# A change to a kernel

A Trainium2 kernel in raw Bass. Each change is traced through the code before it is run; then its result is given, and at the end why.

## The inputs

From the reference program:

~~~python
kernel_name = 'mk_adj_preln_d4_adj_r2_fb45a6'
~~~

The reference program's inputs, by name, type and shape:

~~~text
x: float32 [8, 1024, 128]
adj: int32 [8, 1024, 1024]
L0_gnn_W: float32 [256, 128]
L0_gnn_b: float32 [128]
L1_gnn_W_msg: float32 [128, 128]
L1_gnn_W_upd: float32 [128, 128]
L1_gnn_bias: float32 [128]
L2_gnn_W: float32 [128, 128]
L2_gnn_a: float32 [1, 256]
L3_gnn_W: float32 [128, 128]
L3_gnn_a: float32 [1, 256]
~~~

## The kernel

This version passes the check below. Parts that the changes do not touch are left out, as marked.

~~~python
from contextlib import ExitStack
import numpy as np
import concourse.bass as bass
from concourse import mybir
DT = mybir.dt
ALU = mybir.AluOpType
ACT = mybir.ActivationFunctionType
AX = mybir.AxisListType
B, N, C = 8, 1024, 128
# ... lines 10 to 21 stand in the diff
CODE = 128
HALF = N // 2
SLOPE = 0.2
EPS = 1e-5
# ... lines 26 to 32 stand in the diff
    x_v = x.rearrange("b (t p) c -> b p t c", p=P)
    out_v = out.rearrange("b (t p) c -> b p t c", p=P)
    adj_v = adj.rearrange("b (t p) m -> b p t m", p=P)
    table = [nc.dram_tensor(f"h0_table{i}", [ROWS, C], f32, kind="Internal").ap() for i in range(2)]
    ctx = ExitStack()
    with ctx:
        def sb(name, shape, dt=f32):
            return ctx.enter_context(nc.sbuf_tensor(name, shape, dt))
# ... lines 41 to 44 left out
        ident = sb("ident", [P, P])
        ident16 = sb("ident16", [P, P], f16)
        mask_pos = sb("mask_pos", [P, P], bf16)
        mask_neg = sb("mask_neg", [P, P], bf16)
# ... lines 49 to 64 stand in the diff
        adj_s = sb("adj_s", [P, T, N], f16)
        adj_l = sb("adj_l", [P, 4, N], f16)
        adj_t = [sb(f"adj_t{i}", [P, T, N], f16) for i in range(2)]
# ... lines 68 to 79 stand in the diff
        one_hot = [sb(f"one_hot{i}", [P, T, HALF], f16) for i in range(2)]
        h0_hi, h0_lo = sb("h0_hi", [P, T, C], f16), sb("h0_lo", [P, T, C], f16)
        picked = sb("picked", [P, N])
        ones16 = sb("ones16", [P, P], f16)
        upper = sb("upper", [P, P], f16)
# ... lines 85 to 88 left out
        e_s = [sb(f"e_s{i}", [P, T, HALF]) for i in range(2)]
        e_two = sb("e_two", [P, 2, HALF])
        rel = e_two[:, :, :].rearrange("p a n -> p (a n)")
# ... lines 92 to 114 stand in the diff
        t0 = sb("t0", [P, T])
        var = sb("var", [P, T])
        degsum = [sb(f"degsum{i}", [P, T]) for i in range(2)]
# ... lines 118 to 124 left out
        row = sb("row", [P, N], bf16)
        least = sb("least", [P, 1])
# ... lines 127 to 133 stand in the diff
        ps_t = [ps(f"ps_t{i}", [P, N], f16) for i in range(2)]
        ps_zb = ps_z[0:6, 1, :].bitcast(bf16)
# ... lines 136 to 138 left out
        s_wt = sem("s_wt")
        s_wc = sem("s_wc")
        s_wsd = sem("s_wsd")
        s_wsc = sem("s_wsc")
        s_zero = sem("s_zero")
        s_xl = sem("s_xl")
        s_xs = sem("s_xs")
        s_adj = sem("s_adj")
        s_lead = [sem(f"s_lead{i}") for i in range(2)]
        s_lt = sem("s_lt")
        s_at = sem("s_at")
        s_code = sem("s_code")
        s_codes = sem("s_codes")
        s_coded = sem("s_coded")
        s_h0d = sem("s_h0d")
# ... lines 154 to 156 left out
        s_upto = sem("s_upto")
        s_cnt = sem("s_cnt")
        s_rank = sem("s_rank")
        s_hot = sem("s_hot")
        s_pick = sem("s_pick")
        s_picked = sem("s_picked")
        s_gate = sem("s_gate")
        s_h0 = sem("s_h0")
        s_tab = sem("s_tab")
# ... lines 166 to 171 left out
        s_p0 = sem("s_p0")
# ... lines 173 to 182 left out
        s_mask = sem("s_mask")
# ... lines 184 to 190 left out
        s_peak = sem("s_peak")
# ... lines 192 to 194 left out
        s_o = sem("s_o")
# ... lines 196 to 198 left out
        s_mean, s_meanc = sem("s_mean"), sem("s_meanc")
        s_y = sem("s_y")
        s_out = sem("s_out")
        s_chain = sem("s_chain")
        block = ctx.enter_context(nc.Block())
        units = iter(range(2 * RANKS))
        UNITS_AT = {}
        for place, n in PLACES.items():
            UNITS_AT[place] = [u for _, u in zip(range(n), units)]
        def over_graphs(eng, lead0, body, last):
            lead0()
            body(0, 0, None)
            with eng.Fori(0, (B - 2) // 2) as k:
                body(2 * k + 1, 1, 2 * k)
                body(2 * k + 2, 0, 2 * k + 1)
            body(B - 1, 1, B - 2)
            last()
# ... lines 216 to 222 stand in the diff
            for dst, src in ((b0_s, b0), (b1_s, b1)):
                sp.dma_start(dst[:, :], src.rearrange("(a c) -> a c", a=1).broadcast_to([P, C])).then_inc(s_w, 16)
# ... lines 225 to 244 stand in the diff
            def lead0():
# ... lines 246 to 266 stand in the diff
        @block.gpsimd
        def _(gp):
            G.iota(part_i[:, :], [[0, P]], base=0, channel_multiplier=1).then_inc(s_iota, 1)
            G.iota(group_i[:, :], [[-CODE, Q]], base=CODE * Q, channel_multiplier=0).then_inc(s_iota, 1)
            G.iota(member_i[:, :], [[-MEM, 32]], base=0, channel_multiplier=1).then_inc(s_iota, 1)
# ... lines 272 to 282 left out
            def gate():
                gp.sem_inc(s_gate, 1)
# ... lines 285 to 296 left out
            def pairs(b, i):
                if not (isinstance(b, int) and b == 0 and i < 2):
                    gp.wait_ge(s_lt, T * b + 2 * i - 2)
                    gate()
# ... lines 301 to 310 stand in the diff
                gp.wait_ge(s_tab, 32 * b + 32)
                gate()
                gp.wait_ge(s_idx, b + 1)
# ... lines 314 to 333 stand in the diff
            A_.activation(w3sd[:, :], ps_d[:, 2:4], ACT.Copy).then_inc(s_wsc, 1)
            def lead_tile(b, par, k):
                if k < T:
                    act.wait_ge(s_lt, T * b + k + 1)
                    A_.activation(adj_t[par][:, :, k * P:(k + 1) * P],
                                  ps_t[k % 2][:, :].rearrange("p (j n) -> p j n", j=T), ACT.Copy).then_inc(s_at, 1)
                if k > 0:
                    act.wait_ge(s_code, T * b + k)
                    if k > 2:
                        act.sem_inc(s_gate, 1)
                        act.wait_ge(s_coded, T * b + k - 2)
                    A_.activation(code_s[(k - 1) % 2][:, :], ps_t[(k - 1) % 2][:, :].bitcast(f32)[:, Q:2 * Q],
                                  ACT.Copy).then_inc(s_codes, 1)
# ... lines 347 to 365 stand in the diff
                A_.activation(h_t[:, :], ps_d[:, :], ACT.Relu).then_inc(s_htc, 1)
            def rows_of(n, value):
                act.wait_ge(s_spt, value)
                A_.activation(row[0:n, :], ps_zb[0:n, :], ACT.Copy).then_inc(s_row, 1)
# ... lines 370 to 373 left out
            def exps(d, layer, half, m):
# ... lines 375 to 382 left out
                A_.activation(e_s[half][:, m, :], ps_z[:, slot if one else 0, :], ACT.Exp, scale=k1,
                              bias=bias1[:, m:m + 1]).then_inc(s_e, 1)
# ... lines 385 to 388 left out
                A_.activation(e_two[:, slot, :], ps_z[:, slot if one else 1, :], ACT.Exp, scale=k2,
                              bias=bias2[:, m:m + 1]).then_inc(s_e, 1)
            def sums(d, layer, half):
                for n in range(T // 2):
                    q = half * (T // 2) + n
                    act.wait_ge(s_o, 16 * d + (layer - 2) * 8 + q + 1)
                    A_.activation(att[:, q, :], ps_d[:, (q % 2) * HALF:(q % 2) * HALF + C + 1], ACT.Copy)\
                      .then_inc(s_oc, 1)
# ... lines 397 to 456 stand in the diff
            def mark(ins):
                ins.then_inc(s_chain, 1)
                done[0] += 1
            def step(ins):
                mark(ins)
                dve.wait_ge(s_chain, done[0])
            def clear():
                dve.wait_ge(s_chain, done[0])
# ... lines 465 to 476 stand in the diff
            mark(V.memset(keep[:, :, 0:1], 0.0))
            mark(V.memset(keep[:, :, 1:K8], 1.0))
            mark(V.tensor_copy(ident16[:, :], ident[:, :]))
            mark(V.tensor_copy(identb[:, :], ident[:, :]))
            mark(V.tensor_scalar(mask_pos[:, :], ident[:, :], MASK_GAIN, None, ALU.mult))
# ... lines 482 to 494 stand in the diff
            def norm(src, dst):
                for t in range(T):
                    mark(V.bn_stats(st[:, t, :], src[:, t, :]))
                dve.wait_ge(s_chain, done[0])
# ... lines 499 to 507 left out
                for t in range(T - 1):
                    mark(V.tensor_scalar(dst[:, t, :], src[:, t, :], mv[:, t, 0:1], y0[:, t:t + 1],
                                         ALU.subtract, ALU.mult))
# ... lines 511 to 531 stand in the diff
                                       ALU.is_gt, ALU.mult).then_inc(s_coded, 1)
                dve.wait_ge(s_coded, T * b + t + 1)
                dve.sem_inc(s_gate, 1)
                for r in range(ROUNDS):
                    step(V.max(top[:, t, 8 * r:8 * r + 8], code[:, :]))
                    if r < ROUNDS - 1:
                        step(V.match_replace(code[:, :], top[:, t, 8 * r:8 * r + 8], code[:, :], 0.0))
            def indices(b, par):
# ... lines 540 to 553 left out
            def pooled(b, t):
                dve.wait_ge(s_rows[t % 2], 16 * SLOTS * (T // 2 * b + t // 2 + 1))
                V.tensor_reduce(pool[:, t, :], rows[t % 2][:, :, :].rearrange("p r c -> p c r"), AX.X, ALU.max)\
                 .then_inc(s_pool, 1)
            def rest_of_h0(b):
# ... lines 559 to 575 stand in the diff
                                None, ALU.is_equal).then_inc(s_hot, 1)
            def first_hot(b, par):
                dve.wait_ge(s_rank, 2 * T * (b + 1))
                hot(b, par, 0)
                hot(b, par, 1)
            def take(b, par, u):
                half = slice(u % 2 * HALF, (u % 2 + 1) * HALF)
                dve.wait_ge(s_pick, 2 * RANKS * b + u + 1)
                if u < 2:
                    V.tensor_copy(picked[:, half], ps_a[:, u % 2, :]).then_inc(s_picked, 1)
                else:
                    V.tensor_tensor(picked[:, half], picked[:, half], ps_a[:, u % 2, :], ALU.max).then_inc(s_picked, 1)
                if u + 2 < 2 * RANKS:
                    hot(b, par, u + 2)
# ... lines 590 to 601 stand in the diff
                dve.wait_ge(s_xs, 16 * d + 16)
                mark(V.scalar_tensor_tensor(x_s[:, :, :], upd[:, :, :], 0.0, x_s[:, :, :], ALU.max, ALU.add))
                dve.wait_ge(s_chain, done[0])
            def normed(d, layer):
                norm(x_s, h).then_inc(s_h, 1)
                dve.wait_ge(s_chain, done[0])
            def message_parts(d):
                dve.wait_ge(s_hi, d + 1)
                V.tensor_tensor(rest[:, :, :], ps_z[:, :, :].rearrange("p a (t c) -> p (a t) c", t=T // 2), hi[:, :, :],
                                ALU.subtract).then_inc(s_rest, 1)
                dve.wait_ge(s_mid, d + 1)
                V.tensor_tensor(lo[:, :, :], rest[:, :, :], mid[:, :, :], ALU.subtract).then_inc(s_lo, 1)
# ... lines 614 to 627 left out
            def parts(col, dst, at):
                step(V.tensor_copy(dst[:, :, at], col))
                step(V.tensor_tensor(left[:, :], col, dst[:, :, at], ALU.subtract))
                step(V.tensor_copy(dst[:, :, at + 1], left[:, :]))
                return V.tensor_tensor(dst[:, :, at + 2], left[:, :], dst[:, :, at + 1], ALU.subtract)
# ... lines 633 to 651 stand in the diff
                    step(V.tensor_scalar(left[:, :], att[:, :, C], 0.0, None, ALU.is_equal))
                    step(V.tensor_tensor(rsum[:, :], att[:, :, C], left[:, :], ALU.add))
# ... lines 654 to 669 left out
            def layer3_peaks(d):
# ... lines 671 to 690 left out
                dve.wait_ge(s_chain, done[0])
                step(parts(ucol[:, :], split6, 0))
                parts(vcol[:, :], split6, 3).then_inc(s_sp, 1)
            def layer3_end(d):
                attended(d, 3)
# ... lines 696 to 702 stand in the diff
                    else:
                        i.then_inc(s_y, 1)
                dve.wait_ge(s_chain, done[0])
# ... lines 706 to 774 stand in the diff
        def _(pe):
            mm = nc.tensor.matmul
# ... lines 777 to 786 stand in the diff
                    last = nc.tensor.transpose(dst(t), src[:, t, :], ident[:, :])
# ... lines 788 to 790 left out
            def to_z(t):
# ... lines 792 to 799 stand in the diff
                    if not (isinstance(b, int) and T * b + k < 2):
                        pe.wait_ge(s_coded, T * b + k - 1)
                    for j in range(T):
                        last = nc.tensor.transpose(ps_t[k % 2][:, j * P:(j + 1) * P],
                                                   adj_l[:, k % 4, j * P:(j + 1) * P], ident16[:, :])
                    last.then_inc(s_lt, 1)
                if k > 0:
                    n = k - 1
                    codes = ps_t[n % 2][:, :].bitcast(f32)
                    pe.wait_ge(s_at, T * b + n + 1)
                    for j in range(T):
                        at = adj_t[par][:, j, n * P:(n + 1) * P]
                        mm(codes[:, 32 * j:32 * j + 32], at, weigh[:, :], start=True, stop=True)
# ... lines 813 to 835 stand in the diff
                    if q == 0:
                        pe.wait_ge(s_hot, 2 * RANKS * b + u + 1)
                        if not (isinstance(b, int) and b == 0 and u < 2):
                            pe.wait_ge(s_picked, 2 * RANKS * b + u - 1)
                    for j in (2 * q, 2 * q + 1):
                        for k, part_k in enumerate((h0_hi, h0_lo)):
                            last = mm(ps_a[:, u % 2, :], part_k[:, j, :], one_hot[u % 2][:, j, :],
# ... lines 843 to 845 left out
            def picks(b, place):
                for u in UNITS_AT[place]:
                    pick(b, u)
            def layer0(d, par):
                pe.wait_ge(s_pool, T * d + T)
                pe.wait_ge(s_h0d, 64 * d + 64)
                transposes(h0_d, to_d)
                transposes(pool, to_z).then_inc(s_pt, 1)
                pe.wait_ge(s_h0t, d + 1)
                pe.wait_ge(s_poolt, d + 1)
                for t in range(T):
                    mm(to_d(t), h_t[:, t * P:(t + 1) * P], w0_s[:, 0, :], start=True, stop=False)
                    last = mm(to_d(t), pool_t[:, t * P:(t + 1) * P], w0_s[:, 1, :], start=False, stop=True)
                last.then_inc(s_p0, 1)
# ... lines 860 to 867 left out
            def layer1_in(d):
                h_transposes(d, 1)
                project(to_z, w1m_s[:, :]).then_inc(s_hm, 1)
                project(to_d, w1u_s[:, :]).then_inc(s_up, 1)
            def layer1(d):
                pe.wait_ge(s_adj, 16 * d + 16)
                pe.wait_ge(s_lo, d + 1)
                for j in range(T):
                    for i in range(T):
                        for k, part_k in enumerate((hi, mid, lo)):
                            last = mm(to_z(j), adj_s[:, i, j * P:(j + 1) * P], part_k[:, i, :],
                                      start=(i == 0 and k == 0), stop=(i == T - 1 and k == 2))
                last.then_inc(s_msg, 1)
# ... lines 881 to 891 left out
            def unit(par, slot, gain, sel, row, half, m):
                at = slice(half * HALF, (half + 1) * HALF)
                mm(ps_z[:, slot, :], sel[:, :], row[:, at], start=True, stop=False)
                mm(ps_z[:, slot, :], gain[:, :], mask[par][:, m, at], start=False, stop=True).then_inc(s_z, 1)
            def sums(d, layer, half, n):
# ... lines 897 to 902 left out
                for m in range(T):
# ... lines 904 to 910 stand in the diff
                for u in range(2 * T):
                    if u >= 2:
# ... lines 913 to 921 stand in the diff
                    sums(d, 2, 1, n)
            def layer3(d, par, b, g):
# ... lines 924 to 926 left out
                for half in range(2):
# ... lines 928 to 933 stand in the diff
                for u in range(2 * T):
# ... lines 935 to 937 left out
                    unit(par, 0, mask_pos, sel_a, row, u // T, u % T)
# ... lines 939 to 948 stand in the diff
                    sums(d, 3, 1, n)
                pe.wait_ge(s_oc, 16 * d + 15)
                for m in range(T):
                    last = mm(ps_d[:, 0:C], inv_n[:, :], vmat[:, m, 0:C], start=(m == 0), stop=(m == T - 1))
# ... lines 953 to 970 stand in the diff
            def body(b, par, d):
                more = not (isinstance(b, int) and b == B - 1)
# ... lines 973 to 979 stand in the diff
                        lead_tile(b + 1, 1 - par, k)
            def lead0():
# ... lines 982 to 999 left out
~~~

## The check

Each version is built for the chip and then run in the instruction-level simulator with its race detector on. The run must end, and the outputs must be finite and agree with the reference within bounds. A version can fail by a data race, a semaphore race, a deadlock, NaN or inf, wrong values, a read of memory that it has not written, or a refusal by the build. The simulator fills memory that was never written with NaN and refuses most reads of bytes that still belong to an earlier tile.

## Change 1, to the kernel above

~~~diff
--- before.py
+++ after.py
@@ -10,12 +10,11 @@
 P = 128
 T = N // P
 S = 25
-SLOTS = 18
+SLOTS = 22
 RANKS = S - SLOTS
 SCALE = 4096.0
 ROUNDS = (SLOTS + 7) // 8
 K8 = 8 * ROUNDS
-SPLIT = 4
 MEM = 4
 Q = N // MEM
 PAT = 2 ** MEM
@@ -26,7 +25,7 @@
 FP8_BIG = 2.0 ** 15
 MASK_GAIN = 2.0 ** 85
 ROWS = Q * PAT + 1
-PLACES = {"norm2": 1, "layer2": 4, "norm3": 1, "peaks": 0, "layer3": 8}
+PLACES = {"norm3": 2, "peaks": 2, "layer3": 2 * RANKS - 4}
 def build(nc, x, adj, w0, b0, w1m, w1u, b1, w2, a2, w3, a3, out):
     f32, f16, bf16, i32, u32, fp8 = DT.float32, DT.float16, DT.bfloat16, DT.int32, DT.uint32, DT.float8e5
     V, A_, G = nc.vector, nc.scalar, nc.gpsimd
@@ -49,16 +48,13 @@
         identb = sb("identb", [P, P], bf16)
         group = sb("group", [P, Q], f16)
         weigh = sb("weigh", [P, 32], f16)
-        weigh_f = sb("weigh_f", [P, 32])
-        first_row = sb("first_row", [P, P], f16)
         keep = sb("keep", [P, T, K8])
         sel_a = sb("sel_a", [P, P], bf16)
         sel_b = sb("sel_b", [P, P], bf16)
         inv_n = sb("inv_n", [P, P])
-        zrow = sb("zrow", [1, C])
         w0_s = sb("w0_s", [P, 2, C])
-        w1m_s, w1u_s, w2_s, w3_s = (sb(n, [P, C]) for n in ("w1m_s", "w1u_s", "w2_s", "w3_s"))
-        w2t, w3t = sb("w2t", [P, C]), sb("w3t", [P, C])
+        w1m_s, w1u_s, w2_s = (sb(n, [P, C]) for n in ("w1m_s", "w1u_s", "w2_s"))
+        w3t = sb("w3t", [P, C])
         a2_s, a3_s = sb("a2_s", [P, 2]), sb("a3_s", [P, 2])
         w2sd, w3sd = sb("w2sd", [P, 2]), sb("w3sd", [P, 2])
         b0_s, b1_s = sb("b0_s", [P, C]), sb("b1_s", [P, C])
@@ -68,12 +64,11 @@
         mask = [sb(f"mask{i}", [P, T, N], fp8) for i in range(2)]
         x_lead = sb("x_lead", [P, T, C])
         x_s = sb("x_s", [P, T, C])
-        subsets0 = sb("subsets0", [P, PAT, C])
+        subsets = sb("subsets", [P, PAT, C])
         code_s = [sb(f"code_s{i}", [P, Q]) for i in range(2)]
         code = sb("code", [P, Q])
         top = sb("top", [P, T, K8])
         topi = sb("topi", [P, T, K8], i32)
-        cum = sb("cum", [P, T, K8])
         idx = [sb(f"idx{i}", [P, T, K8], u32) for i in range(2)]
         rows = [sb(f"rows{i}", [P, SLOTS, C]) for i in range(2)]
         pool = sb("pool", [P, T, C])
@@ -92,23 +87,28 @@
         def in_e(i, k, dt=f32):
             flat = e_s[i][:, :, :].rearrange("p t n -> p (t n)").bitcast(dt)
             return flat[:, k * N:(k + 1) * N].rearrange("p (t c) -> p t c", t=T)
-        subsets = [subsets0[:, :, :], e_s[1][:, 0:2 * N // HALF, :].rearrange("p t n -> p (t n)").rearrange("p (r c) -> p r c", r=PAT)]
         setup = in_e(1, 3).rearrange("p t c -> p (t c)")
+        w3_s = setup[:, 7 * P:8 * P]
+        w2t = in_e(1, 2)[:, 0, :]
+        weigh_f = in_e(1, 2)[:, 1, 0:32]
+        zrow = in_e(1, 2)[0:1, 2, :]
         part, upper_f, member = (setup[:, k * P:(k + 1) * P] for k in range(3))
         part_i, member_i = (setup[:, k * P:(k + 1) * P].bitcast(i32) for k in (3, 4))
         member, member_i = member[:, 0:32], member_i[:, 0:32]
         group_i = setup[:, 5 * P:5 * P + Q].bitcast(i32)
         h0_d = in_e(0, 0)
         h0_r = in_e(0, 2)
-        upto = [in_e(0, 6 + i, f16).rearrange("p t c -> p (t c)") for i in range(2)]
+        upto = [in_e(0, j, f16).rearrange("p t c -> p (t c)") for j in range(T)]
         pool_t = in_e(0, 1).rearrange("p t c -> p (t c)")
         upd = in_e(1, 0)
         rest = in_e(1, 1)
+        mean_s = upd[:, 0, :]
         hi, mid, lo = (in_e(1, k, bf16) for k in (4, 5, 6))
         def in_h(k):
             flat = h[:, :, :].rearrange("p t c -> p (t c)").bitcast(i32)
             return flat[:, k * T * K8:(k + 1) * T * K8].rearrange("p (t k) -> p t k", t=T)
         subset, count, over, less = (in_h(k) for k in range(4))
+        cum = in_h(4).bitcast(f32)
         st = sb("st", [P, T, 6])
         mv = sb("mv", [P, T, 2])
         y0 = sb("y0", [P, T])
@@ -127,7 +127,6 @@
         wmax, zmax, peak, ucol, vcol, empty = (sb(n, [P, T]) for n in
                                                ("wmax", "zmax", "peak", "ucol", "vcol", "empty"))
         rsum = sb("rsum", [P, T])
-        mean_s = sb("mean_s", [P, C])
         ps_d = ps("ps_d", [P, N])
         ps_z = ps("ps_z", [P, 2, HALF])
         ps_a = ps("ps_a", [P, 2, HALF])
@@ -216,7 +215,7 @@
         @block.sync
         def _(sp):
             for dst, src in ((w0_s[:, :, :], w0.rearrange("(k p) c -> p k c", p=P)), (w1m_s[:, :], w1m),
-                             (w1u_s[:, :], w1u), (w2_s[:, :], w2), (w3_s[:, :], w3)):
+                             (w1u_s[:, :], w1u), (w2_s[:, :], w2), (w3_s, w3)):
                 sp.dma_start(dst, src).then_inc(s_w, 16)
             for dst, src in ((a2_s, a2), (a3_s, a3)):
                 sp.dma_start(dst[:, :], src.rearrange("a (k c) -> (a c) k", k=2), allow_slow_non_contiguous=True).then_inc(s_w, 16)
@@ -225,20 +224,17 @@
             def lead(b):
                 sp.wait_ge(s_h0, 2 * b)
                 sp.dma_start(x_lead[:, :, :], x[b].rearrange("(p t) c -> p t c", t=T)).then_inc(s_xl, 16)
-            def put_table(b, par):
-                for g in range(2):
-                    sp.wait_ge(s_h0, 2 * b + g + 1)
-                    sp.dma_start(table[par][0:Q * PAT, :].rearrange("(p g r) c -> g p (r c)", g=2, r=PAT)[g],
-                                 subsets[g]).then_inc(s_tab, 16)
+            def put_table(b, par, g):
+                sp.wait_ge(s_h0, 2 * b + g + 1)
+                sp.dma_start(table[par][0:Q * PAT, :].rearrange("(p g r) c -> g p (r c)", g=2, r=PAT)[g],
+                             subsets[:, :, :]).then_inc(s_tab, 16)
             def h0_back(dst, par, done):
                 single = table[par][0:Q * PAT, :].rearrange("(t a r) c -> r a t c", a=P // MEM, r=PAT)
                 for m in range(MEM):
                     sp.dma_start(dst[m:P:MEM], single[PAT // 2 >> m]).then_inc(done, 16)
-            def dense_in(d, par):
+            def dense_in(d):
                 sp.wait_ge(s_out, 16 * d + 16)
                 sp.dma_start(x_s[:, :, :], x_v[d]).then_inc(s_xs, 16)
-                sp.wait_ge(s_tab, 32 * d + 32)
-                h0_back(h0_d, par, s_h0d)
             def dense_out(d):
                 sp.wait_ge(s_y, d + 1)
                 sp.dma_start(out_v[d], x_s[:, :, :]).then_inc(s_out, 16)
@@ -246,21 +242,33 @@
                 sp.sem_inc(s_out, 16)
                 sp.wait_ge(s_const, 1)
                 for i in range(2):
-                    sp.dma_start(table[i][Q * PAT:ROWS, :], zrow[:, :]).then_inc(s_zero, 16)
+                    sp.dma_start(table[i][Q * PAT:ROWS, :], zrow).then_inc(s_zero, 16)
                 lead(0)
-                put_table(0, 0)
+                put_table(0, 0, 0)
+                put_table(0, 0, 1)
             def body(b, par, d):
+                more = not (isinstance(b, int) and b == B - 1)
+                if more:
+                    lead(b + 1)
                 if d is not None:
-                    dense_in(d, 1 - par)
+                    dense_in(d)
                 sp.wait_ge(s_tab, 32 * b + 32)
+                if not (isinstance(b, int) and b == 0):
+                    sp.wait_ge(s_p0, b)
                 h0_back(h0_r, par, s_h0r)
-                if not (isinstance(b, int) and b == B - 1):
-                    lead(b + 1)
-                    put_table(b + 1, 1 - par)
+                if more:
+                    put_table(b + 1, 1 - par, 0)
+                if d is not None:
+                    sp.wait_ge(s_o, 16 * d + 12)
+                else:
+                    sp.wait_ge(s_cnt, 2 * T * b + 2 * T)
+                h0_back(h0_d, par, s_h0d)
+                if more:
+                    put_table(b + 1, 1 - par, 1)
                 if d is not None:
                     dense_out(d)
             def last():
-                dense_in(B - 1, 1)
+                dense_in(B - 1)
                 dense_out(B - 1)
             over_graphs(sp, lead0, body, last)
             sp.wait_ge(s_out, 16 * B + 16)
@@ -301,10 +309,6 @@
                 load_pair(b, i)
             def body(b, par, d):
                 more = not (isinstance(b, int) and b == B - 1)
-                if d is not None:
-                    gp.wait_ge(s_peak, d)
-                    gate()
-                    gp.dma_start(adj_s[:, :, :], adj_v[d]).then_inc(s_adj, 16)
                 if more:
                     pairs(b + 1, 0)
                     pairs(b + 1, 1)
@@ -314,20 +318,22 @@
                 gate()
                 for t in range(T):
                     gather(b, par, t)
-                    if more and t in (1, 2):
-                        pairs(b + 1, t + 1)
+                    if more and t in (2, 3):
+                        pairs(b + 1, t)
+                    if t == 5:
+                        if d is not None:
+                            gp.wait_ge(s_peak, d + 1)
+                            gate()
+                        gp.dma_start(adj_s[:, :, :], adj_v[b]).then_inc(s_adj, 16)
             def lead0():
                 gp.wait_ge(s_zero, 32)
                 for i in range(4):
                     pairs(0, i)
-            def last():
-                gp.wait_ge(s_peak, B - 1)
-                gp.dma_start(adj_s[:, :, :], adj_v[B - 1]).then_inc(s_adj, 16)
-            over_graphs(gp, lead0, body, last)
+            over_graphs(gp, lead0, body, lambda: None)
         @block.scalar
         def _(act):
             act.wait_ge(s_wt, 2)
-            A_.activation(w2t[:, :], ps_d[:, 0:P], ACT.Copy).then_inc(s_wc, 1)
+            A_.activation(w2t, ps_d[:, 0:P], ACT.Copy).then_inc(s_wc, 1)
             A_.activation(w3t[:, :], ps_d[:, P:2 * P], ACT.Copy).then_inc(s_wc, 1)
             act.wait_ge(s_wsd, 2)
             A_.activation(w2sd[:, :], ps_d[:, 0:2], ACT.Copy).then_inc(s_wsc, 1)
@@ -347,19 +353,19 @@
             def first_part(b, par):
                 act.wait_ge(s_h0r, 64 * b + 64)
                 A_.activation(h0_hi[:, :, :], h0_r, ACT.Copy, scale=SCALE).then_inc(s_h0hi, 1)
-            def ranks(b, par, tiles):
-                for j in tiles:
-                    if j == 0:
-                        act.wait_ge(s_at, T * b + T)
-                        act.sem_inc(s_gate, 1)
-                    A_.activation(mask[par][:, j, :], adj_t[par][:, j, :], ACT.Copy, scale=FP8_BIG, bias=-FP8_BIG,
-                                  saturate=False, accum_out=degsum[par][:, j:j + 1]).then_inc(s_mask, 1)
-                    if j < T - 1:
-                        act.wait_ge(s_upto, (T - 1) * b + j + 1)
+            def masks(b, par):
+                act.wait_ge(s_at, T * b + T)
+                act.sem_inc(s_gate, 1)
+                for m in range(T):
+                    A_.activation(mask[par][:, m, :], adj_t[par][:, m, :], ACT.Copy, scale=FP8_BIG, bias=-FP8_BIG,
+                                  saturate=False, accum_out=degsum[par][:, m:m + 1]).then_inc(s_mask, 1)
+            def ranks(b, par):
+                for j in range(T):
+                    act.wait_ge(s_upto, (T - 1) * b + min(j + 1, T - 1))
                     act.wait_ge(s_mask, T * b + j + 1)
                     for half in range(2):
                         act.wait_ge(s_cnt, 2 * T * b + 2 * j + half + 1)
-                        A_.activation(adj_t[par][:, j, half * HALF:(half + 1) * HALF], ps_t[half][:, :].bitcast(f32),
+                        A_.activation(adj_t[par][:, j, half * HALF:(half + 1) * HALF], ps_a[:, half, :],
                                       ACT.Copy).then_inc(s_rank, 1)
             def relu_t(d, layer):
                 act.wait_ge(s_ht, 3 * d + layer)
@@ -397,60 +403,67 @@
             def attention(d, layer, b, par):
                 for m in range(T):
                     exps(d, layer, 0, m)
-                    if m in (1, 5) and b is not None and (layer == 2 or m < 6):
-                        lead_tile(b, par, (2 if layer == 2 else 6) + m // 4)
+                    if m in (1, 5) and b is not None and layer == 2:
+                        lead_tile(b, par, 3 + m // 4)
                 for m in range(T):
                     exps(d, layer, 1, m)
-                    if b is not None and (m == 1 or m == 5 and layer == 2):
-                        lead_tile(b, par, (4 if layer == 2 else 8) + m // 4)
+                    if m in (1, 5) and b is not None and layer == 2:
+                        lead_tile(b, par, 5 + m // 4)
                     if m % 2 == 1:
                         n = m // 2
                         act.wait_ge(s_o, 16 * d + (layer - 2) * 8 + n + 1)
                         A_.activation(att[:, n, :], ps_d[:, (n % 2) * HALF:(n % 2) * HALF + C + 1], ACT.Copy)\
                           .then_inc(s_oc, 1)
                 sums(d, layer, 1)
-            def dense(d, b, par, g):
-                gpar = None if g is None else (g % 2 if isinstance(g, int) else 1 - par)
+            def dense(d, b, par, g, gpar):
                 act.wait_ge(s_pt, d + 1)
                 A_.activation(h_t[:, :], ps_d[:, :], ACT.Copy).then_inc(s_h0t, 1)
                 if g is not None:
-                    ranks(g, gpar, range(0, SPLIT))
+                    first_part(g, gpar)
+                if b is not None:
+                    lead_tile(b, par, 0)
+                    lead_tile(b, par, 1)
                 relu_t(d, 1)
                 act.wait_ge(s_hm, d + 1)
                 A_.activation(hi[:, :, :], ps_z[:, :, :], ACT.Copy).then_inc(s_hi, 1)
                 act.wait_ge(s_rest, d + 1)
                 A_.activation(mid[:, :, :], rest[:, :, :], ACT.Copy).then_inc(s_mid, 1)
+                if b is not None:
+                    lead_tile(b, par, 2)
                 if g is not None:
-                    ranks(g, gpar, range(SPLIT, T))
-                if b is not None:
-                    lead_tile(b, par, 0)
-                    lead_tile(b, par, 1)
+                    masks(g, gpar)
+                    ranks(g, gpar)
                 relu_t(d, 2)
                 vmats(d, 2)
                 rows_of(3, 3 * d + 1)
                 attention(d, 2, b, par)
+                if b is not None:
+                    lead_tile(b, par, 7)
                 act.wait_ge(s_neg, d + 1)
                 A_.activation(upd[:, :, :], upd[:, :, :], ACT.Exp).then_inc(s_exp, 1)
                 relu_t(d, 3)
                 vmats(d, 3)
                 rows_of(3, 3 * d + 2)
+                if b is not None:
+                    lead_tile(b, par, 8)
                 rows_of(6, 3 * d + 3)
                 attention(d, 3, b, par)
                 act.wait_ge(s_mean, d + 1)
-                A_.activation(mean_s[:, :], ps_d[:, 0:C], ACT.Copy).then_inc(s_meanc, 1)
+                A_.activation(mean_s, ps_d[:, 0:C], ACT.Copy).then_inc(s_meanc, 1)
             def body(b, par, d):
                 more = not (isinstance(b, int) and b == B - 1)
-                first_part(b, par)
                 if d is not None:
-                    dense(d, b + 1 if more else None, 1 - par, b)
+                    dense(d, b + 1 if more else None, 1 - par, b, par)
                 else:
-                    ranks(b, par, range(T))
+                    first_part(b, par)
+                    masks(b, par)
+                    ranks(b, par)
                     for k in range(T + 1):
                         lead_tile(b + 1, 1 - par, k)
             def lead0():
                 for k in range(T + 1):
                     lead_tile(0, 0, k)
-            over_graphs(act, lead0, body, lambda: dense(B - 1, None, None, None))
+            over_graphs(act, lead0, body, lambda: dense(B - 1, None, None, None, None))
         @block.vector
         def _(dve):
             done = [0]
@@ -465,12 +478,11 @@
                 dve.sem_clear(s_chain)
                 done[0] = 0
             dve.wait_ge(s_iota, 8)
-            mark(V.memset(zrow[:, :], 0.0))
+            mark(V.memset(zrow, 0.0))
             mark(V.memset(inv_n[:, :], 1.0 / N))
             mark(V.memset(vmat[:, :, C:C + 1], 1.0))
             mark(V.memset(row[:, :], 0.0))
             mark(V.tensor_copy(part[:, :], part_i[:, :]))
-            mark(V.tensor_copy(group[:, :], group_i[:, :]))
             mark(V.tensor_copy(member[:, :], member_i[:, :]))
             mark(V.tensor_copy(upper[:, :], upper_f[:, :]))
             mark(V.memset(ones16[:, :], 1.0))
@@ -482,13 +494,14 @@
             mark(V.tensor_scalar(mask_neg[:, :], ident[:, :], -MASK_GAIN, None, ALU.mult))
             dve.wait_ge(s_chain, done[0])
             mark(V.tensor_scalar(sel_a[:, :], part[:, :], 3.0, None, ALU.is_lt))
+            mark(V.scalar_tensor_tensor(group[:, :], part[:, :].rearrange("p (a n) -> p a n", a=1).broadcast_to([P, 2, P]), 1.0,
+                                        group_i, ALU.is_lt, ALU.mult))
             step(V.tensor_scalar(sel_b[:, :], part[:, :], 3.0, None, ALU.is_ge))
-            mark(V.tensor_scalar(first_row[:, :], part[:, :], 1.0, None, ALU.is_lt))
-            step(V.tensor_scalar(weigh_f[:, :], member[:, :], 0.0, 24.0, ALU.is_equal, ALU.mult))
+            step(V.tensor_scalar(weigh_f, member[:, :], 0.0, 24.0, ALU.is_equal, ALU.mult))
             for m in range(1, MEM):
                 step(V.tensor_scalar(weigh[:, :], member[:, :], float(m), 16.0 + (PAT // 2 >> m), ALU.is_equal, ALU.mult))
-                step(V.tensor_tensor(weigh_f[:, :], weigh_f[:, :], weigh[:, :], ALU.add))
-            step(V.tensor_copy(weigh[:, :], weigh_f[:, :]))
+                step(V.tensor_tensor(weigh_f, weigh_f, weigh[:, :], ALU.add))
+            step(V.tensor_copy(weigh[:, :], weigh_f))
             step(V.scalar_tensor_tensor(sel_b[:, :], part[:, :], 6.0, sel_b[:, :], ALU.is_lt, ALU.mult))
             V.memset(left[:, :], 0.0).then_inc(s_const, 1)
             dve.wait_ge(s_w, 16 * 9)
@@ -511,21 +524,22 @@
                 t = T - 1
                 return V.tensor_scalar(dst[:, t, :], src[:, t, :], mv[:, t, 0:1], y0[:, t:t + 1],
                                        ALU.subtract, ALU.mult)
-            def lead(b, par):
+            def lead_norm(b):
                 dve.wait_ge(s_xl, 16 * b + 16)
                 step(norm(x_lead, x_lead))
-                if not (isinstance(b, int) and b == 0):
-                    dve.wait_ge(s_tab, 32 * b)
-                for g in range(2):
-                    sub = subsets[g]
-                    mark(V.memset(sub[:, 0, :], 0.0))
-                    for m in range(MEM):
-                        mark(V.tensor_scalar(sub[:, PAT // 2 >> m, :], x_lead[:, MEM * g + m, :], 0.0, None, ALU.max))
-                    dve.wait_ge(s_chain, done[0])
-                    step(V.tensor_tensor(sub[:, 3, :], sub[:, 1, :], sub[:, 2, :], ALU.max))
-                    step(V.tensor_tensor(sub[:, 5:8, :], sub[:, 1:4, :], sub[:, 4:5, :].broadcast_to([P, 3, C]), ALU.max))
-                    V.tensor_tensor(sub[:, 9:16, :], sub[:, 1:8, :], sub[:, 8:9, :].broadcast_to([P, 7, C]), ALU.max)\
-                     .then_inc(s_h0, 1)
+            def lead_subsets(b, g):
+                if g == 1 or not (isinstance(b, int) and b == 0):
+                    dve.wait_ge(s_tab, 32 * b + 16 * g)
+                    dve.sem_inc(s_gate, 1)
+                mark(V.memset(subsets[:, 0, :], 0.0))
+                for m in range(MEM):
+                    mark(V.tensor_scalar(subsets[:, PAT // 2 >> m, :], x_lead[:, MEM * g + m, :], 0.0, None, ALU.max))
+                dve.wait_ge(s_chain, done[0])
+                step(V.tensor_tensor(subsets[:, 3, :], subsets[:, 1, :], subsets[:, 2, :], ALU.max))
+                step(V.tensor_tensor(subsets[:, 5:8, :], subsets[:, 1:4, :], subsets[:, 4:5, :].broadcast_to([P, 3, C]),
+                                     ALU.max))
+                V.tensor_tensor(subsets[:, 9:16, :], subsets[:, 1:8, :], subsets[:, 8:9, :].broadcast_to([P, 7, C]),
+                                ALU.max).then_inc(s_h0, 1)
             def tops(b, t):
                 dve.wait_ge(s_codes, T * b + t + 1)
                 V.scalar_tensor_tensor(code[:, :], ps_t[t % 2][:, :].bitcast(f32)[:, 0:Q], 0.0, code_s[t % 2][:, :],
@@ -559,17 +573,14 @@
                 dve.wait_ge(s_h0hi, b + 1)
                 V.scalar_tensor_tensor(h0_lo[:, :, :], h0_r, SCALE, h0_hi[:, :, :], ALU.mult, ALU.subtract)\
                  .then_inc(s_h0lo, 1)
-            def sums_upto(b, par, tiles):
-                for j in tiles:
+            def sums_upto(b, par):
+                dve.wait_ge(s_at, T * b + T)
+                for j in range(1, T):
                     if j == 1:
-                        dve.wait_ge(s_at, T * b + T)
                         V.tensor_copy(upto[1], adj_t[par][:, 0, :]).then_inc(s_upto, 1)
                     else:
-                        if j > 2:
-                            dve.wait_ge(s_cnt, 2 * T * b + 2 * (j - 1))
                         dve.wait_ge(s_upto, (T - 1) * b + j - 1)
-                        V.tensor_tensor(upto[j % 2], upto[(j - 1) % 2], adj_t[par][:, j - 1, :], ALU.add)\
-                         .then_inc(s_upto, 1)
+                        V.tensor_tensor(upto[j], upto[j - 1], adj_t[par][:, j - 1, :], ALU.add).then_inc(s_upto, 1)
             def hot(b, par, u):
                 rank, half = SLOTS + 1 + u // 2, u % 2
                 V.tensor_scalar(one_hot[u % 2][:, :, :], adj_t[par][:, :, half * HALF:(half + 1) * HALF], rank + 0.5,
@@ -590,12 +601,13 @@
             def takes(b, par, place):
                 for u in UNITS_AT[place]:
                     take(b, par, u)
-            def layer0(d):
+            def layer0_in(d):
                 dve.wait_ge(s_pt, d + 1)
                 dve.sem_inc(s_gate, 1)
                 dve.wait_ge(s_picked, 2 * RANKS * (d + 1))
                 V.scalar_tensor_tensor(pool_t, picked[:, :], 1.0 / SCALE, ps_z[:, :, :].rearrange("p a n -> p (a n)"),
                                        ALU.mult, ALU.max).then_inc(s_poolt, 1)
+            def layer0(d):
                 dve.wait_ge(s_p0, d + 1)
                 step(V.tensor_tensor(upd[:, :, :], ps_d[:, :].rearrange("p (t c) -> p t c", t=T),
                                      b0_s[:, None, :].broadcast_to([P, T, C]), ALU.add))
@@ -633,19 +645,13 @@
             def logits(d, layer):
                 dve.wait_ge(s_pv, 2 * d + layer - 1)
                 step(V.tensor_copy(sd[:, :, :], ps_z[:, 0, 0:2 * T].rearrange("p (t k) -> p t k", k=2)))
-            def combine(d, layer, b, g, par):
+            def combine(d, layer, beside):
                 for u in range(2 * T):
                     half, m = u // T, u % T
                     dve.wait_ge(s_e, 64 * d + (layer - 2) * 32 + 2 * u + 2)
                     V.tensor_tensor(e_s[half][:, m, :], e_s[half][:, m, :], e_two[:, u % 2, :],
                                     ALU.min if layer == 2 else ALU.max).then_inc(s_em, 1)
-                    if b is not None and u % 4 == 1 and (layer == 2 or u < 12):
-                        tops(b, (1 if layer == 2 else 5) + u // 4)
-                    if g is not None:
-                        per = 4 if layer == 2 else 2
-                        at = UNITS_AT[f"layer{layer}"]
-                        if u % per == per - 1 and u // per < len(at):
-                            take(g, par, at[u // per])
+                    beside(u)
             def attended(d, layer):
                 dve.wait_ge(s_oc, 16 * d + (layer - 1) * 8)
                 if layer == 2:
@@ -696,7 +702,7 @@
                 step(V.tensor_tensor(x_s[:, :, :], att[:, :, 0:C], x_s[:, :, :], ALU.add))
                 dve.wait_ge(s_meanc, d + 1)
                 for t in range(T):
-                    i = V.scalar_tensor_tensor(x_s[:, t, :], mean_s[:, :], empty[:, t:t + 1], x_s[:, t, :],
+                    i = V.scalar_tensor_tensor(x_s[:, t, :], mean_s, empty[:, t:t + 1], x_s[:, t, :],
                                                ALU.mult, ALU.add)
                     if t < T - 1:
                         mark(i)
@@ -706,69 +712,97 @@
             def body(b, par, d):
                 more = not (isinstance(b, int) and b == B - 1)
                 nxt = b + 1 if more else None
-                rest_of_h0(b)
+                def beside2(u):
+                    if u == 0:
+                        first_hot(b, par)
+                    if more and u % 4 == 1:
+                        tops(nxt, 2 + u // 4)
+                    if u == 6:
+                        pooled(b, 2)
+                def beside3(u):
+                    if u < len(UNITS_AT["peaks"]):
+                        take(b, par, UNITS_AT["peaks"][u])
+                    if u >= 6 and u % 4 == 2 and u // 4 - 1 < len(UNITS_AT["layer3"]):
+                        take(b, par, UNITS_AT["layer3"][u // 4 - 1])
+                    if more and u == 3:
+                        tops(nxt, T - 1)
+                    if u == 5:
+                        pooled(b, 5)
+                    if more and u == 8:
+                        indices(nxt, 1 - par)
+                    if more and u == 12:
+                        lead_subsets(nxt, 0)
                 if d is None:
-                    sums_upto(b, par, range(1, T))
+                    rest_of_h0(b)
+                    sums_upto(b, par)
                     first_hot(b, par)
                     for u in range(2 * RANKS):
                         take(b, par, u)
+                    lead_norm(nxt)
                     for t in range(T):
                         tops(nxt, t)
-                        if t >= 3:
-                            pooled(b, t - 3)
-                    pooled(b, T - 3)
+                        if t >= 2:
+                            pooled(b, t - 2)
+                    indices(nxt, 1 - par)
+                    lead_subsets(nxt, 0)
+                    lead_subsets(nxt, 1)
+                    pooled(b, T - 2)
                 else:
+                    layer0_in(d)
+                    if more:
+                        lead_norm(nxt)
                     layer0(d)
-                    sums_upto(b, par, range(1, SPLIT + 1))
+                    rest_of_h0(b)
                     normed(d, 1)
-                    message_parts(d)
-                    sums_upto(b, par, range(SPLIT + 1, T))
-                    first_hot(b, par)
-                    layer1(d, 1 - par)
                     if more:
                         tops(nxt, 0)
+                    message_parts(d)
+                    if more:
+                        tops(nxt, 1)
+                    sums_upto(b, par)
                     pooled(b, 0)
+                    layer1(d, 1 - par)
                     normed(d, 2)
-                    takes(b, par, "norm2")
                     pooled(b, 1)
                     layer2_logits(d)
-                    combine(d, 2, nxt, b, par)
-                    pooled(b, 2)
+                    combine(d, 2, beside2)
+                    pooled(b, 3)
                     layer2_end(d)
                     normed(d, 3)
+                    if more:
+                        tops(nxt, 6)
                     takes(b, par, "norm3")
-                    pooled(b, 3)
+                    pooled(b, 4)
                     layer3_peaks(d)
-                    takes(b, par, "peaks")
-                    pooled(b, 4)
-                    combine(d, 3, nxt, b, par)
-                    pooled(b, 5)
+                    combine(d, 3, beside3)
+                    if more:
+                        lead_subsets(nxt, 1)
+                    pooled(b, 6)
                     layer3_end(d)
-                if more:
-                    indices(nxt, 1 - par)
-                    lead(nxt, 1 - par)
-                pooled(b, T - 2)
                 pooled(b, T - 1)
                 clear()
             def lead0():
                 for t in range(T):
                     tops(0, t)
                 indices(0, 0)
-                lead(0, 0)
+                lead_norm(0)
+                lead_subsets(0, 0)
+                lead_subsets(0, 1)
                 clear()
             def finish():
                 d = B - 1
+                layer0_in(d)
                 layer0(d)
                 normed(d, 1)
                 message_parts(d)
                 layer1(d, 1)
                 normed(d, 2)
                 layer2_logits(d)
-                combine(d, 2, None, None, 0)
+                combine(d, 2, lambda u: None)
                 layer2_end(d)
                 normed(d, 3)
                 layer3_peaks(d)
-                combine(d, 3, None, None, 0)
+                combine(d, 3, lambda u: None)
                 layer3_end(d)
             over_graphs(dve, lead0, body, finish)
         @block.tensor
@@ -777,10 +811,10 @@
             pe.wait_ge(s_w, 16 * 9)
             pe.wait_ge(s_const, 1)
             nc.tensor.transpose(ps_d[:, 0:P], w2_s[:, :], ident[:, :]).then_inc(s_wt, 1)
-            nc.tensor.transpose(ps_d[:, P:2 * P], w3_s[:, :], ident[:, :]).then_inc(s_wt, 1)
+            nc.tensor.transpose(ps_d[:, P:2 * P], w3_s, ident[:, :]).then_inc(s_wt, 1)
             pe.wait_ge(s_wc, 2)
-            mm(ps_d[:, 0:2], w2t[:, :], a2_s[:, :], start=True, stop=True).then_inc(s_wsd, 1)
-            mm(ps_d[:, 2:4], w3_s[:, :], a3_s[:, :], start=True, stop=True).then_inc(s_wsd, 1)
+            mm(ps_d[:, 0:2], w2t, a2_s[:, :], start=True, stop=True).then_inc(s_wsd, 1)
+            mm(ps_d[:, 2:4], w3_s, a3_s[:, :], start=True, stop=True).then_inc(s_wsd, 1)
             pe.wait_ge(s_wsc, 2)
             def transposes(src, dst):
                 for t in range(T):
@@ -792,8 +826,6 @@
                 return ps_z[:, t // 4, (t % 4) * P:(t % 4 + 1) * P]
             def lead_tile(b, par, k):
                 if k < T:
-                    if k < 2 and not (isinstance(b, int) and b == 0):
-                        pe.wait_ge(s_rank, 2 * T * b)
                     if k % 2 == 0:
                         i = k // 2
                         pe.wait_ge(s_lead[i % 2], 32 * b + 16 * (i // 2) + 16)
@@ -813,23 +845,22 @@
                     for j in range(T):
                         at = adj_t[par][:, j, n * P:(n + 1) * P]
                         mm(codes[:, Q + 32 * j:Q + 32 * j + 32], at, weigh[:, :], start=True, stop=False)
-                        last = mm(codes[:, Q + 32 * j:Q + 32 * j + 32], first_row[:, :], group[:, 32 * j:32 * j + 32],
+                        last = mm(codes[:, Q + 32 * j:Q + 32 * j + 32], ones16[:, :], group[:, 32 * j:32 * j + 32],
                                   start=False, stop=True)
                     last.then_inc(s_code, 1)
-            def count(b, par, tiles):
-                for j in tiles:
+            def count(b, par):
+                if not (isinstance(b, int) and b == 0):
+                    pe.wait_ge(s_picked, 2 * RANKS * b)
+                for j in range(T):
                     if j > 0:
                         pe.wait_ge(s_upto, (T - 1) * b + j)
                     for half in range(2):
                         at = slice(half * HALF, (half + 1) * HALF)
-                        dst = ps_t[half][:, :].bitcast(f32)
                         if j > 0:
                             pe.wait_ge(s_rank, 2 * T * b + 2 * (j - 1) + half + 1)
-                        else:
-                            pe.wait_ge(s_coded, T * b + T)
-                        last = mm(dst, upper[:, :], adj_t[par][:, j, at], start=True, stop=(j == 0))
+                        last = mm(ps_a[:, half, :], upper[:, :], adj_t[par][:, j, at], start=True, stop=(j == 0))
                         if j > 0:
-                            last = mm(dst, ones16[:, :], upto[j % 2][:, at], start=False, stop=True)
+                            last = mm(ps_a[:, half, :], ones16[:, :], upto[j][:, at], start=False, stop=True)
                         last.then_inc(s_cnt, 1)
             def pick(b, u, quarters=range(4)):
                 for q in quarters:
@@ -904,7 +935,7 @@
                     last = mm(ps_d[:, (q % 2) * HALF:(q % 2) * HALF + C + 1], e_s[half][:, m, n * P:(n + 1) * P],
                               vmat[:, m, :], start=(m == 0), stop=(m == T - 1))
                 last.then_inc(s_o, 1)
-            def layer2(d, par, b, g):
+            def layer2(d, par, b):
                 attention_in(d, 2, w2_s[:, :], w2sd[:, :])
                 part_rows(3 * d + 1, split3, 3)
                 pe.wait_ge(s_vm, 2 * d + 1)
@@ -913,9 +944,7 @@
                         pe.wait_ge(s_e, 64 * d + 2 * (u - 1))
                     unit(par, u % 2, mask_neg, sel_a, row, u // T, u % T)
                     if b is not None and u % 4 == 1:
-                        lead_tile(b, par, 2 + u // 4)
-                    if g is not None and u // 4 < len(UNITS_AT["layer2"]):
-                        pick(g, UNITS_AT["layer2"][u // 4], (u % 4,))
+                        lead_tile(b, par, 3 + u // 4)
                     if u >= T + 1 and u % 2 == 1:
                         sums(d, 2, 0, (u - T) // 2)
                 for n in range(T // 2):
@@ -928,6 +957,8 @@
                     last = mm(ps_d[:, half * HALF:(half + 1) * HALF], sel_a[:, :],
                               row[:, half * HALF:(half + 1) * HALF], start=True, stop=True)
                 last.then_inc(s_rb, 1)
+                if b is not None:
+                    lead_tile(b, par, T)
                 if g is not None:
                     picks(g, "peaks")
                 part_rows(3 * d + 3, split6, 6)
@@ -939,10 +970,8 @@
                     if u >= 1:
                         pe.wait_ge(s_e, e)
                     unit(par, 1, mask_pos, sel_b, row, u // T, u % T)
-                    if b is not None and u % 4 == 1 and u < 12:
-                        lead_tile(b, par, 6 + u // 4)
-                    if g is not None and u // 2 < len(UNITS_AT["layer3"]):
-                        pick(g, UNITS_AT["layer3"][u // 2], (2 * (u % 2), 2 * (u % 2) + 1))
+                    if g is not None and u >= 2 and (u - 2) // 4 < len(UNITS_AT["layer3"]):
+                        pick(g, UNITS_AT["layer3"][(u - 2) // 4], ((u - 2) % 4,))
                     if u >= T + 1 and u % 2 == 1:
                         sums(d, 3, 0, (u - T) // 2)
                 for n in range(T // 2):
@@ -953,18 +982,18 @@
                 last.then_inc(s_mean, 1)
             def dense(d, par, b, g):
                 layer0(d, par)
-                if g is not None:
-                    count(g, 1 - par, range(0, SPLIT))
-                layer1_in(d)
-                if g is not None:
-                    count(g, 1 - par, range(SPLIT, T))
-                layer1(d)
                 if b is not None:
                     lead_tile(b, par, 0)
                     lead_tile(b, par, 1)
+                layer1_in(d)
+                if b is not None:
+                    lead_tile(b, par, 2)
+                layer1(d)
                 if g is not None:
-                    picks(g, "norm2")
-                layer2(d, par, b, g)
+                    count(g, 1 - par)
+                layer2(d, par, b)
+                if b is not None:
+                    lead_tile(b, par, 7)
                 if g is not None:
                     picks(g, "norm3")
                 layer3(d, par, b, g)
@@ -973,7 +1002,7 @@
                 if d is not None:
                     dense(d, 1 - par, b + 1 if more else None, b)
                 else:
-                    count(b, par, range(T))
+                    count(b, par)
                     for u in range(2 * RANKS):
                         pick(b, u)
                     for k in range(T + 1):
~~~

### Trace

1. Hunks in order.
- SLOTS 18→22, so RANKS 7→3; SPLIT is gone; PLACES is norm3 2, peaks 2, layer3 2.
- Tensors: `first_row`, `weigh_f`, `zrow`, `w3_s`, `w2t`, `cum`, `mean_s` lose their own space. `w3_s` goes into `setup`, `w2t`/`weigh_f`/`zrow` into `in_e(1, 2)`, `mean_s` into `upd`, `cum` into `h`. `upto` becomes eight f16 views of `e_s[0]`; one `subsets` buffer replaces two.
- SP: `put_table` per group, `h0_back(h0_d…)` moved to the end of the preceding body, `lead` first, new waits on `s_p0`, `s_o`, `s_cnt`.
- Pool queue: `adj_s` loaded after gather 5; pairs moved.
- ScalarE: `masks` and `ranks` split, counts read from `ps_a`, lead tiles moved.
- VectorE: `group` masked, `lead` split in three, `sums_upto` whole, `beside2`/`beside3`.
- TensorE: counts into `ps_a` after layer 1, lead tiles and picks moved.

2. Sizes. ROUNDS = 29//8 = 3 as before, K8 = 24. `cum` is words 768..960 of `h`'s 1024. `w3_s` is setup words 896..1024 and `group_i` is 640..896, so they are disjoint. `w2t`, `weigh_f`, `zrow` sit at 0, 128 and 256 of `in_e(1, 2)`, also disjoint. Ranks tested are 23, 24, 25, six units, and PLACES sums to 2+2+2 = 6.

3. Space. `rows` grows by 2·4·512 = 4096 B. Freed: cum 768, first_row 256, weigh_f 128, and zrow, w3_s, w2t, mean_s at 512 each, 3200 in all. Net +896 B. The printed tensors plus plausible sizes for the unseen ones come near 212,000 B of about 208 KiB (224−16 KiB, by the Trainium skill's SBUF page). Lines 85 to 88 and 118 to 124 are left out, so the total cannot be formed; this remains a residual risk.

4. `group`: `(part < 1) * group_i` leaves row 0 only, and `ones16` as stationary operand sums it, giving what `first_row` gave. Values up to 32768 in steps of 128 are exact in f16. `part` is ready through the `s_chain` wait above, and the following `step` covers the new `mark` before `s_const`. The operand views are [P,2,128] against [P,256]: equal element counts, unequal ranks. Passing code has `A_.activation(hi[:, :, :], ps_z[:, :, :]…)`, 8×128 against 2×512, but on ScalarE. For this VectorE form nothing printed decides, so some doubt stays.

5. Setup aliases: can `hi` overwrite `zrow` while its DMA reads? The Pool queue waits `s_zero, 32` before any pair loads; those loads feed `s_lead`, the transposes and ScalarE, so `hi` comes later. `w3_s` and `w2t` are read by TensorE only in setup among the printed lines; `w3t` stays for layer 3, whose call line is left out.

6. `upto[4:6]` lies on `h0_r`, `upto[2:4]` on `pool_t`, `upto[0:2]` on `h0_d`. Can `upto` overwrite a live one? VectorE runs `layer0(d)`, which waits `s_p0`, so `pool_t` and `h0_d` are consumed; `rest_of_h0(b)` waits `s_h0hi` and reads `h0_r` itself; `sums_upto` follows, and its `s_upto` waits before `upto[2]` and the later tiles cover that read. Next, layer 2 exps write `e_s[0]`: ScalarE has passed `ranks`, with all 16 `s_cnt`. Every `upto[j]` is separate, so dropping the old wait on `s_cnt` loses nothing.

7. `h0_d` for graph b is now loaded in body b after `s_o` ≥ 16d+12. Layer 3, q=3 gives 8+4 = 12, the last read of `e_s[0]`. In body 0, `s_cnt` ≥ 16 means all counts have read `upto`. `h0_r` waits `s_p0` ≥ b = d+1, after the previous layer 3. All three are ordered by TensorE's in-order completion.

8. Table sequence, b=1, d=0: `lead(2)` waits `s_h0` ≥ 4, both groups of graph 1, done in body 0. `lead_subsets(2, 0)` at u=12 waits `s_tab` ≥ 64. SP then stores group 0 on `s_h0` ≥ 5, waits `s_o` ≥ 12, and waits `s_h0` ≥ 6. VectorE's group 1 waits `s_tab` ≥ 80, reached by group 0's store alone. Does this cycle? SP's `s_o` wait depends on TensorE u=15, and VectorE runs combine to the end before group 1, so no. Two stores are never in flight together on `s_tab`. Table reuse follows `h0_d` (through `s_h0d`, layer 0, `s_p0`) and all pooled gathers.

9. Counts in `ps_a`: `pe.wait_ge(s_picked, 2 * RANKS * b)` frees both banks from earlier takes. Tile j, half h waits `s_rank` for j−1, h. Picks wait `s_hot`, which `first_hot` issues after `s_rank` 16(b+1). ScalarE overwrites `adj_t[j]` after `s_upto` min(j+1, 7), so its reader has finished, and after `s_cnt`. Removing `s_coded` and `s_rank` from the `ps_t` path leaves only lead tiles there, guarded by `s_coded`.

10. Lead tiles: TensorE has 0,1 after layer 0, 2 after layer1_in, 3..6 at u=1,5,9,13, 7 after layer 2, 8 in layer 3. Tile 2 waits tops 0, which waits codes from ScalarE's tile 1; that waits only `h0_r`, hence `s_p0`. Tops 1 follows ScalarE tile 2, after `mid`. Tile 3 needs tops 1; tile 4 tops 2 at VectorE u=1; tile 7 tops 5 at u=13. Tops 6 follows layer 2's end, and tops 7 at u=3 follows ScalarE's tile 8, which waits TensorE after `s_rb`, itself after `rows_of(3, 3d+2)`. The chain runs forward.

11. Picks: units 0,1 after tile 7 use hots from u=0 of layer 2. Units 2,3 need takes 0,1 in norm3, before `layer3_peaks`. Unit 4 at TensorE u=2..5 needs take 2 at VectorE u=0, and is taken at u=6; unit 5 at u=6..9 needs take 3 at u=1, taken at u=10. Quarters `(u-2) % 4` run 0..3. No circle.

12. Pool queue: pair 2 follows gather 2 (needs pooled 0), pair 3 follows gather 3 (needs pooled 1). Both pools precede layer 2's combine, while tiles 4 and 6 come inside it. The `s_peak` wait stands after gather 5, and only pooled 0..4 precede `layer3_peaks`, so gathers 6 and 7 may wait. `s_adj` reaches 16(b+1) in body b, meeting layer 1's 16d+16. In body 0, tops 3 needs pair 2, hence pooled 0, done at t=2; tops 5 needs pooled 1, done at t=3. Both hold.

13. `mean_s` in `upd`: written after `s_mean`, on a matmul behind all reads of `e_s[1]`; read after `s_meanc`; overwritten by the next layer 0 behind its wait on `s_p0`, which follows TensorE's wait on `s_pool` for `pooled(b, T - 1)`, issued after that read. `indices` at u=8 writes `h` words after layer 3's transposes of `h`, and tops 7 came at u=3. The idx buffer it fills belongs to a graph whose gathers were pooled.

14. Weighing: no fault is found on the traced paths. The riskiest access is `upto[4]` over `h0_r`, closed by the `s_h0hi` wait in `rest_of_h0(b)` and, for VectorE's own read there, by the `s_upto` waits in `sums_upto(b, par)`. Build doubts are the near-full SBUF and the operand ranks in `group`. The version is expected to pass.

Verdict before the run: it passes the check (chance of passing: 77 in 100).

### Result

The version passed the check.

## Why change 1 passed

A near version deadlocked:

~~~text
DeadlockException: Deadlock detected!
simulate(): machine quiescent with 7 timeline(s) still parked — deadlock:
  Core 0: ACT waits for PE, PE waits for PL, PL waits for DVE, DVE waits for ACT.
  The program has branches, so an instruction said to be still to come may never run.
  Core 0: ACT is stuck at I-2702 (Activation, kernel.py:344): s_lt (Sem113) is 12 and must be >= 13. PE I-7758 (Matmult, kernel.py:836) would add 1, but comes 8 instructions after I-7750, where PE is stuck; 19 more instructions would add to it.
[cut]
~~~

From that version to this one:

~~~diff
--- before.py
+++ after.py
@@ -742,9 +742,8 @@
                     for t in range(T):
                         tops(nxt, t)
-                        if t >= 3:
-                            pooled(b, t - 3)
+                        if t >= 2:
+                            pooled(b, t - 2)
                     indices(nxt, 1 - par)
                     lead_subsets(nxt, 0)
-                    pooled(b, T - 3)
                     lead_subsets(nxt, 1)
                     pooled(b, T - 2)
~~~

The tightest spot is body 0. The change moves pair 2 from after gather 1 to after gather 2 (`if more and t in (2, 3):`, `pairs(b + 1, t)`), and only two `rows` buffers exist, so gather 2 should need `pooled(b, 0)`. Gather's own body is left out.

ScalarE's `lead_tile` with k=4 first waits `s_lt` for tile 4, which pair 2 supplies, and only then copies tile 3's codes. So `tops(nxt, 3)` needs pair 2, and `pooled(b, 0)` must precede it. `if t >= 2:` with `pooled(b, t - 2)` puts it after tops 2.

The near version had `if t >= 3:`, so pooled 0 stood behind tops 3. Its message fits: ACT stops with `s_lt` 12, needing 13 = 8·1+4+1. PE is stuck 8 instructions before the increment, which fits one group of eight transposes for tile 4, so likely at the `s_lead` wait. PL waits for DVE (likely gather 2 for pooled 0), and DVE waits for ACT (likely tops 3 for `s_codes` 12).

The kernel before the change kept `t >= 3` safely because `more and t in (1, 2)` placed pair 2 after gather 1. The rule comes from the code, and the message agrees.

On a chip. No chip run of this version is shown, and a pass in the simulator leaves that open.

The trace in hindsight. Step 12 decided it: "tops 3 needs pair 2, hence pooled 0, done at t=2; tops 5 needs pooled 1, done at t=3." Both recount correctly, and the near run confirms the first dependency.

One slip: step 10 says ScalarE's tile 1 "waits only `h0_r`". `lead_tile` with k=1 also waits `s_lt` at 8b+2 and `s_code` at 8b+1; the order still runs forward.

Step 3's "near 212,000" rests on unseen sizes. The pass settles the two open doubts, SBUF space and the unequal operand ranks in `group`, for the build. Steps 12 and 13 lean on the left-out `layer3_peaks` and `indices`, and step 12 also on the unseen part of the gather code.

To carry over. When a load is moved behind a later gather in an in-order queue, check that the consumer which frees that gather's buffer is issued before any work that needs the load. Count the stage lag too: here tile 3's codes are copied only after tile 4 has been transposed.
